# Two transformer layers: attention, then mixture-of-experts feed-forward, on 16 sequences

A Trainium2 kernel in raw Bass, and a series of changes to it. Each change is traced through the code, then its result is given.

The kernel keeps all tokens in `g.x` in SBUF and runs attention, a feed-forward layer, a second attention and a second feed-forward layer over them. Each feed-forward layer works through 8 chunks of 512 tokens, and each step has 9 slots, one for each of 8 routed experts and a last one; `FF` names the slots of the per-chunk tasks. PE runs the gate, the spreading of gate values, and the up and down matmuls; ScalarE applies Silu and copies PSUM out, VectorE forms hidden values, gates and the residual, and GpSimd takes part of the low-order splits. PSUM is cut by hand into fixed banks: `T` for small turned tiles, `SB`, and pairs for `H1`, `H3` and `Y`. Semaphores wrapped in `Events` count finished instructions per chunk or sequence, and waits on those counts order the engines, also where one layer's steps run beside those of the next.

## The inputs

The reference program's inputs, by name, type and shape:

~~~text
L0_attn_a_x: float32 [16, 256, 128]
L0_attn_a_Wqkv: float32 [384, 128]
L0_attn_a_bqkv: float32 [384]
L0_attn_a_Wproj: float32 [128, 128]
L0_attn_a_bproj: float32 [128]
L0_attn_a_qn_w: float32 [8]
L0_attn_a_kn_w: float32 [8]
L0_attn_b_Wq: float32 [128, 128]
L0_attn_b_Wk: float32 [128, 128]
L0_attn_b_Wv: float32 [128, 128]
L0_attn_b_Wo: float32 [128, 128]
L0_attn_b_lambda_q1: float32 [8]
L0_attn_b_lambda_k1: float32 [8]
L0_attn_b_lambda_q2: float32 [8]
L0_attn_b_lambda_k2: float32 [8]
L0_ffn_gate_w: float32 [8, 128]
L0_ffn_w1: float32 [8, 128, 128]
L0_ffn_w2: float32 [8, 128, 128]
L0_ffn_w3: float32 [8, 128, 128]
L0_ffn_w1s: float32 [1, 128, 128]
L0_ffn_w2s: float32 [1, 128, 128]
L0_ffn_w3s: float32 [1, 128, 128]
~~~

## The kernel

This version passes the check below. Parts that the changes do not touch are left out, as marked.

~~~python
from contextlib import ExitStack
import numpy as np
import concourse.bass as bass
from concourse import mybir
F32 = mybir.dt.float32
F32R = mybir.dt.float32r
I32 = mybir.dt.int32
U32 = mybir.dt.uint32
ALU = mybir.AluOpType
ACT = mybir.ActivationFunctionType
AX = mybir.AxisListType
P = 128
NSEQ, SEQ, DIM = 16, 256, 128
NT = NSEQ * SEQ // P
HEADS = 16
HD = 8
LN_EPS = 1e-5
RMS_EPS_A = 1e-6
RMS_EPS_B = 1e-5
SCALE = 1.0 / float(np.sqrt(HD))
LAMBDA_INIT = 0.8 - 0.6 * float(np.exp(-0.3))
E = 8
NCH, CH = 8, 512
UNITS = 16
class Events:
    def __init__(self, ctx, nc, name, per):
        self.make = lambda: ctx.enter_context(nc.semaphore(name))
        self.taken = None
        self.per = per
    @property
    def sem(self):
        if self.taken is None:
            self.taken = self.make()
        return self.taken
    def upto(self, n, j=None):
        value = (n * self.per + (self.per if j is None else j)).at
        return max(value, 0) if isinstance(value, int) else value
class Step:
    def __init__(self, register, turns, offset):
        self.register, self.turns, self.offset = register, turns, offset
    def __add__(self, x):
        return Step(self.register, self.turns, self.offset + x)
    def __sub__(self, x):
        return self + -x
    def __mul__(self, x):
        return Step(self.register, self.turns * x, self.offset * x)
    @property
    def at(self):
        if self.register is None:
            return self.offset
        return self.register * self.turns + self.offset if self.offset else self.register * self.turns
class Shared:
    pass
def bc(ap, shape):
    return ap.broadcast_to(shape)
def setup(nc, ctx, g, d):
# ... lines 57 to 85 left out
    PARTS = 4
    W = NT // PARTS
    x_loaded = [ctx.enter_context(nc.semaphore(f"setup_x_loaded{i}")) for i in range(PARTS)]
    small_loaded = ctx.enter_context(nc.semaphore("setup_small_loaded"))
    g.late_loaded = ctx.enter_context(nc.semaphore("setup_late_loaded"))
    g.late_count = 16 * len(late_loads)
    zeroed = ctx.enter_context(nc.semaphore("setup_zeroed"))
    dve_step = ctx.enter_context(nc.semaphore("setup_dve_step"))
    var_ready = ctx.enter_context(nc.semaphore("setup_var_ready"))
    dev_ready = ctx.enter_context(nc.semaphore("setup_dev_ready"))
    dots_ready = ctx.enter_context(nc.semaphore("setup_dots_ready"))
    lam_ready = ctx.enter_context(nc.semaphore("setup_lam_ready"))
    stat = ctx.enter_context(nc.sbuf_tensor("setup_stat", [P, NT, 6], F32))
    mv = ctx.enter_context(nc.sbuf_tensor("setup_mv", [P, NT, 2], F32))
    tiny = ctx.enter_context(nc.sbuf_tensor("setup_tiny", [P, 64], F32))
    with nc.Block() as block:
        @block.sync
        def _(sp):
            for i in range(PARTS):
                sp.dma_start(g.x[:, i * W:(i + 1) * W, :], x_view[:, i * W:(i + 1) * W, :]).then_inc(x_loaded[i], 16)
            for out, in_ in late_loads:
                sp.dma_start(out, in_).then_inc(g.late_loaded, 16)
# ... lines 108 to 129 left out
            def step(ins):
                count[0] += 1
                ins.then_inc(dve_step, 1)
                dve.wait_ge(dve_step, count[0])
# ... lines 134 to 158 left out
STAGE_A = {"norm": 3, "xb": 3, "xt": 2, "qkv": 2, "xt_sb": 2, "qkv_sb": 2, "square": 2, "sums": 2, "newton": 2,
           "operands": 2, "lo": 2, "v": 1, "kt": 1, "qp": 1, "kt_sb": 1, "qp_sb": 1, "otr": -1, "atr": -1, "pj": -1,
           "tokens": -1, "at_sb": -1, "residual": -1, "rstd": -1}
AT_A = {
# ... lines 163 to 167 left out
def attention_a(nc, ctx, g, psum):
    AT = AT_A
    VW, NB, EH = 8, 4, 2
    NEX = HEADS // EH
# ... lines 172 to 175 left out
    def ev(name, per):
        return Events(ctx, nc, f"a_{name}", per)
# ... lines 178 to 184 left out
    def bank(i):
        return psum[:, 512 * i:512 * i + 512]
    S = [bank(i) for i in range(4)]
    PV = bank(4)[:, 0:SEQ]
    QK, XB, OB = bank(5), bank(6), bank(7)
# ... lines 190 to 201 left out
    def due(task, part, h, k):
        return [STAGE_A[task] - late for late in (0, 1)
                if AT[task][part] == h + HEADS * late and 0 <= k + STAGE_A[task] - late < NSEQ]
    def tensor(pe):
        def turn(dst, src):
            for q in range(4):
                ins = pe.transpose(dst[:, q * P:(q + 1) * P], src[:, q * P:(q + 1) * P], g.identity[:])
            return ins
# ... lines 210 to 244 left out
            def q_turn(m, km, c):
                if c == 0:
                    pe.wait_ge(kt_sb.sem, kt_sb.upto(m))
                else:
                    pe.wait_ge(qp_sb.sem, qp_sb.upto(m, 1))
                turn(QK, qs[:, km % 2, c]).then_inc(qp_mm.sem, 1)
            def x_turn(m, km):
                pe.wait_ge(xn_sb.sem, xn_sb.upto(m))
                pe.wait_ge(qkv_sb.sem, qkv_sb.upto(m - 1))
                for c in range(2):
                    ins = pe.transpose(XB[:, c * P:(c + 1) * P], xn[:, km % 2, c, :], g.identity[:])
                ins.then_inc(xt_mm.sem, 1)
            def project(m, km, c):
                pe.wait_ge(xt_sb.sem, xt_sb.upto(m))
                pe.wait_ge(qkv_sb.sem, qkv_sb.upto(m, c))
                pe.matmul(XB[:, 0:3 * P], xt[:, c * P:(c + 1) * P], wqkv[:],
                          start=True, stop=True).then_inc(qkv_mm.sem, 1)
# ... lines 262 to 269 left out
            def a_turn(m, km):
                pe.wait_ge(otr_used.sem, otr_used.upto(m))
                for c in range(2):
                    ins = pe.transpose(OB[:, c * P:(c + 1) * P], an[:, c, :], g.identity[:])
                ins.then_inc(atr_mm.sem, 1)
            def out_project(m, km):
                pe.wait_ge(at_sb.sem, at_sb.upto(m))
                for c in range(2):
                    ins = pe.matmul(OB[:, c * P:(c + 1) * P], at[:, c * P:(c + 1) * P], wout[:],
                                    start=True, stop=True)
                ins.then_inc(pj_mm.sem, 1)
# ... lines 281 to 305 left out
    def scalar(act):
        def four(ap):
            return ap.rearrange("p (q t) -> p q t", q=4)
        def body(n, k, part=range(HEADS)):
# ... lines 310 to 320 left out
            for h in part:
# ... lines 322 to 340 left out
                for off in due("at_sb", 0, h, k):
                    m, km = n + off, k + off
                    act.wait_ge(atr_mm.sem, atr_mm.upto(m))
                    act.activation(at[:], OB[:, 0:SEQ], ACT.Copy).then_inc(at_sb.sem, 1)
        return body
    def gpsimd(pool):
        def body(n, k, part=range(HEADS)):
# ... lines 348 to 352 left out
            for h in part:
                for off in due("xb", 0, h, k):
                    m = n + off
                    pool.wait_ge(xn_sb.sem, xn_sb.upto(m))
                    pool.tensor_tensor(X2[:, m.at, :].rearrange("p (c d) -> p c d", c=2),
                                       X2[:, m.at, :].rearrange("p (c d) -> p c d", c=2),
                                       bc(g.bproj[:].unsqueeze(1), [P, 2, DIM]), ALU.add).then_inc(xb_sb.sem, 1)
                for off in due("newton", 0, h, k):
                    m = n + off
# ... lines 362 to 384 left out
    def vector(dve):
        def body(n, k, part=range(HEADS)):
            att, out = 0 <= k < NSEQ, 0 <= k - 1 < NSEQ
            def normalise(m, km):
                dve.wait_ge(xt_mm.sem, xt_mm.upto(m - 2))
                for c in range(2):
                    dve.tensor_scalar(xn[:, km % 2, c, :], g.x[:, ((m) * 2 + c).at, :],
                                      pair_of(mean, m, c), pair_of(rstd, m, c),
                                      ALU.subtract, ALU.mult).then_inc(xn_sb.sem, 1)
            def split(m, km, i, dst):
                d4 = dst[:, km % 2, :, :].rearrange("p c (h s d) -> p (c h) s d", s=4, d=HD)
                o = d4[:, :, 0:2, :] if i == 0 else d4[:, :, 0:3:2, :]
                src = qh[:, i, :].rearrange("p (h d) -> p h d", d=HD).unsqueeze(2)
                dve.tensor_copy(o.bitcast(F32R), bc(src, [P, 32, 2, HD])).then_inc(hi_sb.sem, 1)
# ... lines 399 to 413 left out
            def first_guess(m):
# ... lines 415 to 417 left out
                dve.tensor_reduce(ss[:], sq[:].rearrange("p (h d) -> p h d", d=HD),
                                  AX.X, ALU.add).then_inc(ss_sb.sem, 1)
                dve.wait_ge(ss_sb.sem, ss_sb.upto(m))
                dve.tensor_scalar(g.s_v[:], ss[:], 1.0 / HD, RMS_EPS_A, ALU.mult, ALU.add
# ... lines 422 to 427 left out
                dve.tensor_scalar(y[:].bitcast(I32), g.s_i[:], -1.0, float(0x5F3759DF),
                                  ALU.mult, ALU.add).then_inc(seed.sem, 1)
            def tokens(m, km, c):
                dve.wait_ge(otr_mm.sem, otr_mm.upto(m, c + 1))
# ... lines 432 to 435 left out
                dve.tensor_tensor(an[:, c, :].rearrange("p (h d) -> p h d", d=HD), o3[:, :, 0:VW],
                                  bc(rs[:].unsqueeze(2), [P, HEADS, VW]),
                                  ALU.mult).then_inc(otr_used.sem, 1)
            def residual(m):
                dve.wait_ge(pj_mm.sem, pj_mm.upto(m))
                dve.wait_ge(xb_sb.sem, xb_sb.upto(m))
                dve.tensor_tensor(X2[:, (m).at, :], OB[:, 0:SEQ], X2[:, (m).at, :],
                                  ALU.add).then_inc(x_sb.sem, 1)
                dve.wait_ge(x_sb.sem, x_sb.upto(m))
                dve.wait_ge(rstd_sb.sem, rstd_sb.upto(m - 1))
                dve.memset(g.s_pad[:, 3:4], 0.0)
                for c in range(2):
                    ins = dve.bn_stats(g.s_bn[:, c, :], g.x[:, (m * 2 + c).at, :])
                ins.then_inc(bn_sb.sem, 1)
                dve.wait_ge(bn_sb.sem, bn_sb.upto(m))
                dve.memset(g.s_pad[:, 3:4], 0.0)
                for c in range(2):
                    ins = dve.bn_aggr(g.s_mv[:, c, :], g.s_bn[:, c, :])
                ins.then_inc(mv_sb.sem, 1)
                dve.wait_ge(mv_sb.sem, mv_sb.upto(m))
                dve.tensor_scalar(g.s_vare[:], g.s_mv[:, 0:2, 1], LN_EPS, None, ALU.add).then_inc(vare_sb.sem, 1)
                dve.tensor_copy(mean_next[:, :].rearrange("p (n c) -> p n c", c=2)[:, (m).at, :],
                                g.s_mv[:, 0:2, 0])
            def o_keep(m, km, q):
                dve.wait_ge(pv_mm.sem, pv_mm.upto(m, q + 1))
                if q == 0:
                    dve.wait_ge(otr_mm.sem, otr_mm.upto(m - 2))
                dve.tensor_copy(ot[:, km % 2, q, :], PV).then_inc(ot_sb.sem, 1)
# ... lines 464 to 468 left out
            for h in part:
# ... lines 470 to 478 left out
                for c in range(2):
                    for off in due("tokens", c, h, k):
                        tokens(n + off, k + off, c)
                    for off in due("qkv_sb", c, h, k):
# ... lines 483 to 486 left out
                        dve.tensor_tensor(qkv[:, km % 2, :, c, :],
                                          XB[:, 0:3 * P].rearrange("p (a d) -> p a d", a=3),
                                          g.bqkv[:].rearrange("p (a d) -> p a d", a=3),
                                          ALU.add).then_inc(qkv_sb.sem, 1)
                    for off in due("qp_sb", c, h, k):
                        m, km = n + off, k + off
# ... lines 493 to 510 left out
def pair_of(ap, n, c):
    return ap[:, :].rearrange("p (n c) -> p n c", c=2)[:, n.at, c:c + 1]
STAGE_B = {"norm": 4, "xt": 3, "qkv": 3, "rot": 3, "sum": 2, "split": 2, "lo": 2, "kt": 2, "qp": 2, "max": 2, "v": 1,
           "qf": 1, "otr": -1, "tokens": -1, "sq2": -1, "mean": -1, "pow": -1, "head": -1, "atr": -1, "pj": -1,
           "residual": -1, "rstd": -1}
AT_B = {
# ... lines 517 to 521 left out
PAIRS = HEADS // 2
def attention_b(nc, ctx, g, psum, before):
    VW = 16
# ... lines 525 to 528 left out
    def ev(name, per):
        return Events(ctx, nc, f"b_{name}", per)
# ... lines 531 to 536 left out
    def bank(i):
        return psum[:, 512 * i:512 * i + 512]
    XB, QK, PV, OB = bank(0), bank(1), bank(6)[:, 0:SEQ], bank(7)
    M, S = psum[:, 1024:2048], psum[:, 2048:3072]
# ... lines 541 to 552 left out
    def due(task, part, h, k):
        return [STAGE_B[task] - late for late in (0, 1)
                if AT_B[task][part] == h + HEADS * late and 0 <= k + STAGE_B[task] - late < NSEQ]
    def half(ap, p):
        return ap[:, 2 * p:2 * p + 2, :].rearrange("p q t -> p (q t)")
    def tensor(pe):
        def turn(src, p):
            for q in range(2):
                for c in range(2):
                    ins = pe.transpose(QK[:, (2 * q + c) * P:(2 * q + c + 1) * P],
                                       src[:, c, (2 * p + q) * P:(2 * p + q + 1) * P], g.identity[:])
            return ins
        def body(n, k, part=range(HEADS)):
            att, out = 0 <= k < NSEQ, 0 <= k - 1 < NSEQ
            def score_waits(i):
                if i == 0:
                    pe.wait_ge(kt_sb.sem, kt_sb.upto(n))
                if i % 4 == 0:
                    pe.wait_ge(qf_sb.sem, qf_sb.upto(n, i // 4 + 1))
                pe.wait_ge(ex_sb.sem, ex_sb.upto(n, i))
            def scores(i, c):
                for j in range(2):
                    q, r, o = i // 2, 32 * (2 * (i % 2) + j), 512 * j + SEQ * c
                    ins = pe.matmul(S[:, o:o + SEQ], kt[r:r + 32, k % 2, q, c * P:(c + 1) * P],
                                    qt[r:r + 32, k % 2, q, :], start=True, stop=True)
                return ins
            def max_waits(m, km, i):
                if km == 0 and i == 0:
                    pe.wait_ge(before.h_sb.sem, before.h_sb.upto(Step(None, 0, NCH - 1)))
                if i % 4 == 0:
                    pe.wait_ge(kt_sb.sem, kt_sb.upto(m, i // 4 + 1))
# ... lines 584 to 603 left out
            def k_turn(m, km, p):
                if p == 1:
                    pe.wait_ge(qp_sb.sem, qp_sb.upto(m))
                else:
# ... lines 608 to 610 left out
                    else:
                        pe.wait_ge(before.xe_sb.sem, before.xe_sb.upto(Step(None, 0, NCH - 1)))
                turn(ks[:, km % 2], p).then_inc(kt_mm.sem, 1)
            def q_turn(m, km, p):
# ... lines 615 to 631 left out
            def x_turn(m, km):
                pe.wait_ge(xn_sb.sem, xn_sb.upto(m))
                if km == 0:
                    pe.wait_ge(before.st_sb.sem, before.st_sb.upto(Step(None, 0, NCH - 1)))
                else:
                    pe.wait_ge(qkv_sb.sem, qkv_sb.upto(m - 1))
                for c in range(2):
                    ins = pe.transpose(XB[:, c * P:(c + 1) * P], xn[:, km % 2, c, :], g.identity[:])
                ins.then_inc(xt_mm.sem, 1)
            def project(m, km, c):
# ... lines 642 to 645 left out
                pe.matmul(XB[:, 0:3 * P], xt[:, c * P:(c + 1) * P], wqkv[:],
                          start=True, stop=True).then_inc(qkv_mm.sem, 1)
            def o_turn(m, km, c):
                pe.wait_ge(ot_sb.sem, ot_sb.upto(m))
                pe.wait_ge(x_sb.sem, x_sb.upto(m - 1))
                pe.wait_ge(otr_used.sem, otr_used.upto(m, c))
                for q in range(4):
# ... lines 653 to 706 left out
    def scalar(act):
        def body(n, k, part=range(HEADS)):
# ... lines 709 to 717 left out
            def o_keep(m, km, q):
                act.wait_ge(pv_mm.sem, pv_mm.upto(m, q + 1))
                if q == 0:
                    act.wait_ge(otr_mm.sem, otr_mm.upto(m - 2))
                act.activation(ot[:, km % 2, q, :], PV, ACT.Copy).then_inc(ot_sb.sem, 1)
            for h in part:
                if att and h % 2 == 0:
# ... lines 725 to 730 left out
                for p in range(2):
                    for off in due("qf", p, h, k):
                        m, km = n + off, k + off
                        act.wait_ge(qf_mm.sem, qf_mm.upto(m, p + 1))
                        act.activation(half(qt[:, km % 2], p), QK, ACT.Copy).then_inc(qf_sb.sem, 1)
                    for off in due("kt", p, h, k):
                        m, km = n + off, k + off
                        act.wait_ge(kt_mm.sem, kt_mm.upto(m, p + 1))
                        act.activation(half(kt[:, km % 2], p), QK, ACT.Copy).then_inc(kt_sb.sem, 1)
                    for off in due("qp", p, h, k):
                        m, km = n + off, k + off
                        act.wait_ge(qp_mm.sem, qp_mm.upto(m, p + 1))
                        act.wait_ge(mx_mm.sem, mx_mm.upto(m - 1, 4 * p + 4))
                        act.activation(half(qp, p), QK, ACT.Copy).then_inc(qp_sb.sem, 1)
                for off in due("xt", 0, h, k):
                    m, km = n + off, k + off
                    act.wait_ge(xt_mm.sem, xt_mm.upto(m))
                    act.wait_ge(qkv_mm.sem, qkv_mm.upto(m - 1))
                    act.activation(xt[:], XB[:, 0:SEQ], ACT.Copy).then_inc(xt_sb.sem, 1)
                for c in range(2):
                    for off in due("qkv", c, h, k):
# ... lines 752 to 755 left out
                        act.activation(qkv[:, km % 2, :, c, :],
                                       XB[:, 0:3 * P].rearrange("p (a d) -> p a d", a=3),
                                       ACT.Copy).then_inc(qkv_sb.sem, 1)
                for off in due("v", 0, h, k):
                    m, km = n + off, k + off
                    act.wait_ge(pv_mm.sem, pv_mm.upto(m - 2))
                    act.wait_ge(qkv_sb.sem, qkv_sb.upto(m))
                    act.activation(v1[:, km % 2, :, 0:8, 0:VW],
                                   qkv[:, km % 2, 2, :, :].rearrange("p c (h d) -> p c h d", d=VW),
                                   ACT.Copy).then_inc(v_sb.sem, 1)
                for off in due("atr", 0, h, k):
                    m, km = n + off, k + off
                    act.wait_ge(atr_mm.sem, atr_mm.upto(m))
                    act.activation(at[:], OB[:, 0:SEQ], ACT.Copy).then_inc(at_sb.sem, 1)
        return body
    def gpsimd(pool):
        def body(n, k, part=range(HEADS)):
            for h in part:
                for off in due("sum", 0, h, k):
# ... lines 775 to 777 left out
                    pool.tensor_tensor(qh[:].rearrange("p a d -> p (a d)"), g.s_rot[:, 0, :],
                                       g.s_rot[:, 1, :], ALU.add).then_inc(qh_sb.sem, 1)
                for i, (dst, s) in enumerate(((qs, 2), (ks, 1))):
                    for off in due("lo", i, h, k):
# ... lines 782 to 812 left out
    def vector(dve):
        def body(n, k, part=range(HEADS)):
# ... lines 815 to 819 left out
            def maxima(m, km, i):
# ... lines 821 to 823 left out
                dve.tensor_reduce(o[:, r:r + 2, 2 * p:2 * p + 2, 24:25].bitcast(F32R),
                                  M.rearrange("p (r j s) -> p r j s", r=2, j=2),
                                  AX.X, ALU.max, negate=True).then_inc(mx_sb.sem, 1)
            def normalise(m, km):
                if km < 3:
# ... lines 829 to 844 left out
            def tokens(m, c):
# ... lines 846 to 858 left out
                dve.tensor_tensor(a2[:, c, :].rearrange("p (h d) -> p h d", d=VW),
                                  t4[:, :, 0, :], t4[:, :, 1, :], ALU.add).then_inc(a2_sb.sem, 1)
            def mean_square(m):
                dve.wait_ge(sq2_sb.sem, sq2_sb.upto(m))
                dve.tensor_reduce(g.s_ms2[:], g.s_sq2[:].rearrange("p (h d) -> p h d", d=16),
                                  AX.X, ALU.add).then_inc(ms_sb.sem, 1)
                dve.wait_ge(ms_sb.sem, ms_sb.upto(m))
                dve.wait_ge(inv2_sb.sem, inv2_sb.upto(m - 1))
                f = (1.0 - LAMBDA_INIT) ** -2
                dve.tensor_scalar(g.s_var2[:], g.s_ms2[:], f / 16, f * RMS_EPS_B,
                                  ALU.mult, ALU.add).then_inc(var_sb.sem, 1)
            def head_norm(m):
                dve.wait_ge(inv2_sb.sem, inv2_sb.upto(m))
                dve.wait_ge(atr_mm.sem, atr_mm.upto(m - 1))
                dve.tensor_tensor(an[:].rearrange("p c (h d) -> p (c h) d", d=16),
                                  a2[:].rearrange("p c (h d) -> p (c h) d", d=16),
                                  bc(g.s_inv2[:].unsqueeze(2), [P, 16, 16]), ALU.mult).then_inc(an_sb.sem, 1)
            def residual(m):
                dve.wait_ge(pj_mm.sem, pj_mm.upto(m))
                dve.tensor_tensor(X2[:, (m).at, :], OB[:, 0:SEQ], X2[:, (m).at, :],
                                  ALU.add).then_inc(x_sb.sem, 1)
                dve.wait_ge(x_sb.sem, x_sb.upto(m))
                dve.wait_ge(rstd_sb.sem, rstd_sb.upto(m - 1))
                dve.memset(g.s_pad[:, 3:4], 0.0)
                for c in range(2):
                    ins = dve.bn_stats(g.s_bn[:, c, :], g.x[:, (m * 2 + c).at, :])
                ins.then_inc(bn_sb.sem, 1)
                dve.wait_ge(bn_sb.sem, bn_sb.upto(m))
                dve.memset(g.s_pad[:, 3:4], 0.0)
                for c in range(2):
                    ins = dve.bn_aggr(g.s_mv[:, c, :], g.s_bn[:, c, :])
                ins.then_inc(mv_sb.sem, 1)
                dve.wait_ge(mv_sb.sem, mv_sb.upto(m))
                dve.tensor_scalar(g.s_vare[:], g.s_mv[:, 0:2, 1], LN_EPS, None, ALU.add).then_inc(vare_sb.sem, 1)
                dve.tensor_copy(mean_next[:, :].rearrange("p (n c) -> p n c", c=2)[:, (m).at, :],
                                g.s_mv[:, 0:2, 0])
# ... lines 895 to 911 left out
                    head_norm(n + off)
                for off in due("residual", 0, h, k):
                    residual(n + off)
        return body
    layer = Shared()
    layer.tensor, layer.scalar, layer.gpsimd, layer.vector = tensor, scalar, gpsimd, vector
    layer.ex_sb, layer.qkv_sb, layer.qf_sb, layer.mx_sb, layer.ot_sb = ex_sb, qkv_sb, qf_sb, mx_sb, ot_sb
    layer.rstd_sb = rstd_sb
    return layer
LOW_ON_DVE = (2, 5, 6, 7)
BESIDE = {-3: (0, 0, 0, 0, 1, 1, 1, 2, 2, 2, 3, 3, 3, 4, 4, 4),
          -2: (4, 5, 5, 5, 6, 6, 6, 6, 7, 7, 7, 8, 8, 8, 8, 8)}
SLOT_AT = (0, 2, 3, 6, 9, 9, 12, 14, 15)
FF = {
    "norm": 8, "x_turn": 0, "xt_sb": 0, "logits": 1, "best": 1, "pow": (2, 2, 2, 2), "gates": 5, "s_turn": 6,
    "st_sb": 6, "residual": 0, "rstd": 0,
}
def feed_forward(nc, ctx, g, tag, psum, before, out=None):
    first = tag == "f"
    mean, rstd = (g.mean[1], g.rstd[1]) if first else (g.mean[3], g.rstd[3])
    mean_next, rstd_next = g.mean[2], g.rstd[2]
    X4 = g.x[:, :, :].rearrange("p (n c) d -> p n (c d)", c=4)
    xn, xt, st, ssp = g.f_xn, g.f_xt, g.f_st, g.f_ss
    xe, xe_hi, xe_lo = g.f_xe, g.f_xe_hi, g.f_xe_lo
    T, SB = psum[:, 0:512], psum[:, 512:1024]
    H1 = [psum[:, 1024:1536], psum[:, 1536:2048]]
    H3 = [psum[:, 2048:2560], psum[:, 2560:3072]]
    Y = [psum[:, 3072:3584], psum[:, 3584:4096]]
    NE = E + 1
    last = Step(None, 0, NSEQ - 1)
    PIECES = 4
    def ev(name, per):
        return Events(ctx, nc, f"{tag}_{name}", per)
    xn_sb, xt_mm, xt_sb, lg_mm, lg_sb = ev("xn_sb", 4), ev("xt_mm", 1), ev("xt_sb", 1), ev("lg_mm", 1), ev("lg_sb", 1)
    top_sb, idx_sb, ix_sb, sh_sb, pw_sb = ev("top_sb", 1), ev("idx_sb", 1), ev("ix_sb", 1), ev("sh_sb", 1), ev("pw_sb", PIECES)
    gs_sb, m_sb, sc_sb, hi_sb, lo_sb = ev("gs_sb", 2), ev("m_sb", 3), ev("sc_sb", 2), ev("hi_sb", 1), ev("lo_sb", 1)
    st_mm, st_sb = ev("st_mm", 1), ev("st_sb", 1)
    sb_mm, xe_sb, xe_hi_sb = ev("sb_mm", E), ev("xe_sb", E), ev("xe_hi_sb", NE)
    xe_lo_pool, xe_lo_dve = ev("xe_lo_pool", NE - len(LOW_ON_DVE)), ev("xe_lo_dve", len(LOW_ON_DVE))
    h1_mm, h3_mm, g_sb, h_sb = ev("h1_mm", NE), ev("h3_mm", NE), ev("g_sb", NE), ev("h_sb", NE)
    y_mm, x_sb = ev("y_mm", NE), ev("x_sb", 1)
    bn_sb, mv_sb, vare_sb, rstd_sb = ev("bn_sb", 1), ev("mv_sb", 1), ev("vare_sb", 1), ev("rstd_sb", 1)
    stored = ctx.enter_context(nc.semaphore(f"{tag}_stored"))
    def ahead(n, k, e, by):
        if e + by < NE:
            return [(n, k, e + by)] if 0 <= k < NCH else []
        return [(n + 1, k + 1, e + by - NE)] if 0 <= k + 1 < NCH else []
    def ring(e):
        return e % 4 if e < E else 4
    def low_of(e):
        on_dve = e in LOW_ON_DVE
        return (xe_lo_dve if on_dve else xe_lo_pool,
                sum((x in LOW_ON_DVE) == on_dve for x in range(e + 1)))
    def tensor(pe):
        def body(n, k, part=range(E + 1)):
            run, gate = 0 <= k < NCH, 0 <= k + 1 < NCH
            def spread(m, km, e):
                if e == 0:
                    pe.wait_ge(st_sb.sem, st_sb.upto(m))
                    pe.wait_ge(xe_sb.sem, xe_sb.upto(m - 1))
                else:
                    pe.wait_ge(xe_sb.sem, xe_sb.upto(m, e))
                pe.matmul(SB, g.select[:, e, :], st[:, km % 2, :],
                          start=True, stop=True).then_inc(sb_mm.sem, 1)
            def thrice(dst, w_hi, w_lo, x_hi, x_lo):
                pe.matmul(dst, w_hi, x_hi, start=True, stop=False)
                pe.matmul(dst, w_lo, x_hi, start=False, stop=False)
                return pe.matmul(dst, w_hi, x_lo, start=False, stop=True)
# ... lines 980 to 984 left out
                x_hi, x_lo = xe_hi[:, ring(e), :], xe_lo[:, ring(e), :]
                q = (e + km) % 2
                if e >= 2:
                    pe.wait_ge(g_sb.sem, g_sb.upto(m, e - 1))
                elif km > 0:
                    pe.wait_ge(g_sb.sem, g_sb.upto(m - 1, 8 + e))
                thrice(H1[q], g.w1_hi[:, e, :], g.w1_lo[:, e, :], x_hi, x_lo).then_inc(h1_mm.sem, 1)
                if e >= 2:
                    pe.wait_ge(h_sb.sem, h_sb.upto(m, e - 1))
                elif km > 0:
                    pe.wait_ge(h_sb.sem, h_sb.upto(m - 1, 8 + e))
                thrice(H3[q], g.w3_hi[:, e, :], g.w3_lo[:, e, :], x_hi, x_lo).then_inc(h3_mm.sem, 1)
            def down(e):
                pe.wait_ge(h_sb.sem, h_sb.upto(n, e + 1))
                if e == 0:
                    pe.wait_ge(x_sb.sem, x_sb.upto(n - 2))
                q = (e + k) % 2
                for t in range(4):
                    ins = pe.matmul(Y[k % 2][:, t * P:(t + 1) * P], g.f_h[:, q, t * P:(t + 1) * P],
                                    g.w2[:, e, :], start=(e == 0 and t == 0), stop=(e == NE - 1 and t == 3),
                                    skip_group_check=True)
                ins.then_inc(y_mm.sem, 1)
            def x_turn():
                if k == -1:
                    pe.wait_ge(before.ex_sb.sem, before.ex_sb.upto(last))
                    pe.wait_ge(before.qkv_sb.sem, before.qkv_sb.upto(last))
                    if not first:
                        pe.wait_ge(before.qf_sb.sem, before.qf_sb.upto(last))
                        pe.wait_ge(before.mx_sb.sem, before.mx_sb.upto(last))
                pe.wait_ge(xn_sb.sem, xn_sb.upto(n + 1))
                pe.wait_ge(st_sb.sem, st_sb.upto(n))
                for t in range(4):
                    ins = pe.transpose(T[:, t * P:(t + 1) * P], xn[:, t, :], g.identity[:])
                ins.then_inc(xt_mm.sem, 1)
            def logits():
                pe.wait_ge(xt_sb.sem, xt_sb.upto(n + 1))
                for t in range(4):
                    ins = pe.matmul(T[:, t * E:(t + 1) * E], xt[:, (k + 1) % 2, t * P:(t + 1) * P], g.gate[:],
                                    start=True, stop=True)
                ins.then_inc(lg_mm.sem, 1)
            def s_turn():
                pe.wait_ge(lo_sb.sem, lo_sb.upto(n + 1))
                for t in range(4):
                    ins = pe.transpose(T[:, t * P:(t + 1) * P], ssp[:, t, :], g.identity[:])
                ins.then_inc(st_mm.sem, 1)
            for e in part:
                for m, km, next_e in ahead(n, k, e, 1):
                    up(m, km, next_e)
                for m, km, next_e in ahead(n, k, e, 3):
                    if next_e not in (0, E):
                        spread(m, km, next_e)
                if gate and e == FF["x_turn"]:
                    x_turn()
                if gate and e == FF["logits"]:
                    logits()
                if gate and e == FF["s_turn"]:
                    s_turn()
                if run:
                    down(e)
                for m, km, next_e in ahead(n, k, e, 3):
                    if next_e == 0:
                        spread(m, km, next_e)
        return body
    def scalar(act):
        def body(n, k, part=range(E + 1)):
            run, gate = 0 <= k < NCH, 0 <= k + 1 < NCH
            def silu(m, km, e):
                act.wait_ge(h1_mm.sem, h1_mm.upto(m, e + 1))
                if e >= 2:
                    act.wait_ge(h_sb.sem, h_sb.upto(m, e - 1))
                elif km > 0:
                    act.wait_ge(h_sb.sem, h_sb.upto(m - 1, 8 + e))
                q = (e + km) % 2
                act.activation(g.f_g[:, q, :], H1[q], ACT.Silu).then_inc(g_sb.sem, 1)
            def high(m, km, e):
                if e < E:
                    act.wait_ge(xe_sb.sem, xe_sb.upto(m, e + 1))
                    src = xe[:, e % 2, :]
                else:
                    act.wait_ge(xt_sb.sem, xt_sb.upto(m))
                    src = xt[:, km % 2, :]
                if 4 <= e < E:
                    act.wait_ge(h3_mm.sem, h3_mm.upto(m, e - 3))
                elif km > 0:
                    act.wait_ge(h3_mm.sem, h3_mm.upto(m - 1, e + 5 if e < E else NE))
                act.activation(xe_hi[:, ring(e), :], src, ACT.Copy).then_inc(xe_hi_sb.sem, 1)
            for e in part:
                for m, km, next_e in ahead(n, k, e, 1):
                    silu(m, km, next_e)
                if k == -1 and e == FF["best"]:
                    act.wait_ge(sh_sb.sem, sh_sb.upto(n + 1))
                    act.activation(g.f_p[:], g.f_sh[:], ACT.Exp).then_inc(pw_sb.sem, PIECES)
                if gate and e == FF["st_sb"]:
                    act.wait_ge(st_mm.sem, st_mm.upto(n + 1))
                    act.activation(st[:, (k + 1) % 2, :], T, ACT.Copy).then_inc(st_sb.sem, 1)
                for m, km, next_e in ahead(n, k, e, 3):
                    high(m, km, next_e)
                if gate and e == FF["xt_sb"]:
                    act.wait_ge(xt_mm.sem, xt_mm.upto(n + 1))
                    if k > 0:
                        act.wait_ge(xe_lo_pool.sem, xe_lo_pool.upto(n - 1))
                    act.activation(xt[:, (k + 1) % 2, :], T, ACT.Copy).then_inc(xt_sb.sem, 1)
        return body
    def gpsimd(pool):
        def body(n, k, part=range(E + 1)):
            gate = 0 <= k + 1 < NCH
            def low(m, km, e):
                src = xe[:, e % 2, :] if e < E else xt[:, km % 2, :]
                pool.wait_ge(xe_hi_sb.sem, xe_hi_sb.upto(m, e + 1))
                pool.tensor_tensor(xe_lo[:, ring(e), :], src, xe_hi[:, ring(e), :],
                                   ALU.subtract).then_inc(xe_lo_pool.sem, 1)
# ... lines 1096 to 1112 left out
    def vector(dve):
        def body(n, k, part=range(E + 1)):
# ... lines 1115 to 1124 left out
            def low_part(e):
                dve.wait_ge(xe_hi_sb.sem, xe_hi_sb.upto(n, e + 1))
                dve.tensor_tensor(xe_lo[:, ring(e), :], xe[:, e % 2, :], xe_hi[:, ring(e), :],
                                  ALU.subtract).then_inc(xe_lo_dve.sem, 1)
            def hidden(m, km, e):
                dve.wait_ge(g_sb.sem, g_sb.upto(m, e + 1))
                dve.wait_ge(h3_mm.sem, h3_mm.upto(m, e + 1))
                if e >= 2:
                    dve.wait_ge(y_mm.sem, y_mm.upto(m, e - 1))
                elif km > 0:
                    dve.wait_ge(y_mm.sem, y_mm.upto(m - 1, 8 + e))
                q = (e + km) % 2
                dve.tensor_tensor(g.f_h[:, q, :], H3[q], g.f_g[:, q, :], ALU.mult).then_inc(h_sb.sem, 1)
            def normalise(m):
                if k == -1:
# ... lines 1140 to 1147 left out
            def best():
                dve.wait_ge(lg_mm.sem, lg_mm.upto(n + 1))
                dve.tensor_copy(g.f_lg[:], T[:, 0:4 * E]).then_inc(lg_sb.sem, 1)
                dve.wait_ge(lg_sb.sem, lg_sb.upto(n + 1))
                dve.memset(g.s_pad[:, 0:1], 0.0)
                for t in range(4):
# ... lines 1154 to 1169 left out
                dve.wait_ge(m_sb.sem, m_sb.upto(n + 1, 2))
                dve.tensor_tensor(g.f_m[:, 0, :, :], g.f_m[:, 0, :, :], g.f_m[:, 1, :, :], ALU.add).then_inc(m_sb.sem, 1)
            def gates():
                dve.wait_ge(pw_sb.sem, pw_sb.upto(n + 1))
                p3 = g.f_p[:].rearrange("p (t e) -> p t e", e=E)
                dve.tensor_reduce(g.f_sum[:], p3, AX.X, ALU.add).then_inc(gs_sb.sem, 1)
                dve.wait_ge(gs_sb.sem, gs_sb.upto(n + 1, 1))
                dve.reciprocal(g.f_rs[:], g.f_sum[:]).then_inc(gs_sb.sem, 1)
                dve.wait_ge(m_sb.sem, m_sb.upto(n + 1))
                dve.tensor_tensor(g.f_m[:, 1, :, :], p3, g.f_m[:, 0, :, :], ALU.mult).then_inc(sc_sb.sem, 1)
                dve.wait_ge(gs_sb.sem, gs_sb.upto(n + 1))
                dve.wait_ge(sc_sb.sem, sc_sb.upto(n + 1, 1))
                dve.tensor_tensor(g.f_m[:, 0, :, :], g.f_m[:, 1, :, :],
                                             bc(g.f_rs[:].unsqueeze(2), [P, 4, E]), ALU.mult).then_inc(sc_sb.sem, 1)
                dve.wait_ge(sc_sb.sem, sc_sb.upto(n + 1))
                dve.wait_ge(st_mm.sem, st_mm.upto(n))
                dve.tensor_copy(ssp[:, :, 0:E].bitcast(F32R), g.f_m[:, 0, :, :]).then_inc(hi_sb.sem, 1)
                dve.wait_ge(hi_sb.sem, hi_sb.upto(n + 1))
                dve.tensor_tensor(ssp[:, :, E:2 * E], g.f_m[:, 0, :, :], ssp[:, :, 0:E], ALU.subtract).then_inc(lo_sb.sem, 1)
            def residual(n, k):
                dve.wait_ge(y_mm.sem, y_mm.upto(n))
                dve.tensor_tensor(X4[:, n.at, :], Y[k % 2], X4[:, n.at, :], ALU.add).then_inc(x_sb.sem, 1)
                if first:
                    dve.wait_ge(x_sb.sem, x_sb.upto(n))
                    dve.wait_ge(rstd_sb.sem, rstd_sb.upto(n - 1))
                    dve.memset(g.s_pad[:, 3:4], 0.0)
                    for c in range(4):
                        ins = dve.bn_stats(g.f_bn[:, c, :], g.x[:, (n * 4 + c).at, :])
                    ins.then_inc(bn_sb.sem, 1)
                    dve.wait_ge(bn_sb.sem, bn_sb.upto(n))
                    dve.memset(g.s_pad[:, 3:4], 0.0)
                    for c in range(4):
                        ins = dve.bn_aggr(g.s_mv[:, c, :], g.f_bn[:, c, :])
                    ins.then_inc(mv_sb.sem, 1)
                    dve.wait_ge(mv_sb.sem, mv_sb.upto(n))
                    dve.tensor_scalar(g.f_vare[:], g.s_mv[:, :, 1], LN_EPS, None, ALU.add).then_inc(vare_sb.sem, 1)
                    dve.tensor_copy(mean_next[:, :].rearrange("p (n c) -> p n c", c=4)[:, n.at, :],
                                    g.s_mv[:, :, 0])
# ... lines 1208 to 1226 left out
    def sync(sp):
        view = out.rearrange("(n s) (c p) d -> n p (s c) d", s=2, p=P)
        with sp.Fori(0, NCH) as n:
            sp.wait_ge(x_sb.sem, x_sb.upto(Step(n, 1, 0)))
            sp.dma_start(view[n], g.x[:, :, :].rearrange("p (n c) d -> p n c d", c=4)[:, n, :, :]
                         ).then_inc(stored, 16)
        sp.wait_ge(stored, 16 * NCH)
    layer = Shared()
    layer.tensor, layer.scalar, layer.gpsimd, layer.vector, layer.sync = tensor, scalar, gpsimd, vector, sync
# ... lines 1236 to 1265 left out
def program(nc, d, out):
    with ExitStack() as ctx:
        g = Shared()
        def sb(name, shape, dt=F32):
            return ctx.enter_context(nc.sbuf_tensor(name, shape, dt))
# ... lines 1271 to 1289 left out
        g.s_qkv, g.s_qh = sb("s_qkv", [P, 2, 3, 2, P]), sb("s_qh", [P, 2, 256])
        g.s_qs, g.s_ks = sb("s_qs", [P, 2, 2, 512]), sb("s_ks", [P, 2, 2, 512])
        g.s_v1 = sb("s_v1", [P, 2, 2, HEADS, 32])
        g.s_kt, g.s_qt = sb("s_kt", [P, 2, 4, SEQ], F32R), sb("s_qt", [P, 2, 4, SEQ], F32R)
        g.s_qp = sb("s_qp", [P, 4, SEQ], F32R)
        g.s_probs = sb("s_probs", [P, 8, 2, SEQ])
        g.s_ot, g.s_an, g.s_at = sb("s_ot", [P, 2, 4, SEQ]), sb("s_an", [P, 2, DIM]), sb("s_at", [P, SEQ])
        g.s_sq, g.s_ss, g.s_vh = sb("s_sq", [P, 512]), sb("s_ss", [P, 64]), sb("s_vh", [P, 64])
        g.s_v, g.s_i, g.s_y, g.s_yt = sb("s_v", [P, 64]), sb("s_i", [P, 64], I32), sb("s_y", [P, 64]), sb("s_yt", [P, 64])
        g.s_rs, g.s_tv, g.s_a2 = sb("s_rs", [P, HEADS]), sb("s_tv", [P, 256]), sb("s_a2", [P, 2, DIM])
        g.s_rot, g.s_pad = sb("s_rot", [P, 2, 512]), sb("s_pad", [P, 4])
        g.s_sq2, g.s_ms2, g.s_var2, g.s_inv2 = (sb(x, [P, w]) for x, w in (
            ("s_sq2", 256), ("s_ms2", 16), ("s_var2", 16), ("s_inv2", 16)))
        g.s_bn, g.s_vare = sb("s_bn", [P, 2, 6]), sb("s_vare", [P, 2])
        g.f_xn, g.f_xt = sb("f_xn", [P, 4, DIM]), sb("f_xt", [P, 2, CH])
        g.f_ss, g.f_st = sb("f_ss", [P, 4, P]), sb("f_st", [P, 2, CH], F32R)
        g.f_xe, g.f_g, g.f_h = (sb(x, [P, 2, CH]) for x in ("f_xe", "f_g", "f_h"))
        g.f_xe_hi, g.f_xe_lo = sb("f_xe_hi", [P, 5, CH], F32R), sb("f_xe_lo", [P, 5, CH], F32R)
        g.f_lg, g.f_sh, g.f_p = (sb(x, [P, 4 * E]) for x in ("f_lg", "f_sh", "f_p"))
        g.f_top, g.f_idx, g.f_ix = sb("f_top", [P, 4, E]), sb("f_idx", [P, 4, E], U32), sb("f_ix", [P, 4, 2])
        g.f_m, g.f_sum, g.f_rs = sb("f_m", [P, 2, 4, E]), sb("f_sum", [P, 4]), sb("f_rs", [P, 4])
        g.f_bn, g.f_vare = sb("f_bn", [P, 4, 6]), sb("f_vare", [P, 4])
        psum = ctx.enter_context(nc.psum_tensor("psum", [P, 4096], F32))
        setup(nc, ctx, g, d)
        a = attention_a(nc, ctx, g, psum)
        f = feed_forward(nc, ctx, g, "f", psum, a)
        b = attention_b(nc, ctx, g, psum, f)
        h = feed_forward(nc, ctx, g, "h", psum, b, out)
        for layer, following, first in ((a, f, -3), (b, h, -1)):
            with nc.Block() as block:
                @block.tensor
                def _(pe):
                    attention_steps(pe, layer.tensor(pe), first, following.tensor(pe))
                @block.scalar
                def _(act):
                    attention_steps(act, layer.scalar(act), first, following.scalar(act))
                @block.gpsimd
                def _(pool):
                    attention_steps(pool, layer.gpsimd(pool), first, following.gpsimd(pool))
                @block.vector
                def _(dve):
                    attention_steps(dve, layer.vector(dve), first, following.vector(dve))
# ... lines 1332 to 1334 left out
                def _(pe):
                    feed_forward_steps(pe, following.tensor(pe), after and after.tensor(pe))
                @block.scalar
                def _(act):
                    feed_forward_steps(act, following.scalar(act), after and after.scalar(act))
                @block.gpsimd
                def _(pool):
                    feed_forward_steps(pool, following.gpsimd(pool), after and after.gpsimd(pool))
                @block.vector
                def _(dve):
                    feed_forward_steps(dve, following.vector(dve), after and after.vector(dve))
                if following is h:
                    @block.sync
                    def _(sp):
                        h.sync(sp)
def constants():
# ... lines 1351 to 1355 left out
    iota = np.tile(np.arange(E, dtype=np.float32), (P, 1))
# ... lines 1357 to 1363 left out
    def table(f):
        both = np.stack([f * scale * HD ** -0.5, f / scale])
        both = np.tile(both.reshape(2, 2, P, 1, HD), (1, 1, 1, HEADS, 1))
        return np.ascontiguousarray(both.transpose(2, 0, 1, 3, 4).reshape(P, 512).astype(np.float32))
    return {"identity": identity, "select": select, "iota": iota,
            "rope_cos": table(np.cos(freqs)), "rope_sin": table(np.sin(freqs) * sign)}
def kernel(**inputs):
    import concourse.bacc as bacc
    from concourse.bass_utils import run_bass_kernel_spmd
    def get(name):
        return np.asarray(inputs[name])
# ... lines 1375 to 1388 left out
    for name, array in arrays.items():
        array = np.ascontiguousarray(array)
        given[f"in_{name}"] = array
        d[name] = nc.dram_tensor(f"in_{name}", array.shape, mybir.dt.from_np(array.dtype), kind="ExternalInput").ap()
    out = nc.dram_tensor("out_0", (NSEQ, SEQ, DIM), F32, kind="ExternalOutput").ap()
# ... lines 1394 to 1397 left out
~~~

## The check

Each version is built for the chip and then run in the instruction-level simulator with its race detector on. The run must end, and the outputs must be finite and agree with the reference within bounds. A version can fail by a data race (a PSUM bank conflict among them), a semaphore race, a deadlock, NaN or inf, wrong values, a read of memory that it has not written, or a refusal by the build. The simulator fills memory that was never written with NaN and refuses most reads of bytes that still belong to an earlier tile.

## Change 1, to the kernel above

This one passes the check and is taken as given; later changes start from it.

~~~diff
--- before.py
+++ after.py
@@ -924,7 +924,7 @@
 SLOT_AT = (0, 2, 3, 6, 9, 9, 12, 14, 15)
 FF = {
     "norm": 8, "x_turn": 0, "xt_sb": 0, "logits": 1, "best": 1, "pow": (2, 2, 2, 2), "gates": 5, "s_turn": 6,
-    "st_sb": 6, "residual": 0, "rstd": 0,
+    "st_sb": 6, "y_keep": 0, "y_turn": 3, "residual": 3, "rstd": 3,
 }
 def feed_forward(nc, ctx, g, tag, psum, before, out=None):
     first = tag == "f"
@@ -949,7 +949,7 @@
     sb_mm, xe_sb, xe_hi_sb = ev("sb_mm", E), ev("xe_sb", E), ev("xe_hi_sb", NE)
     xe_lo_pool, xe_lo_dve = ev("xe_lo_pool", NE - len(LOW_ON_DVE)), ev("xe_lo_dve", len(LOW_ON_DVE))
     h1_mm, h3_mm, g_sb, h_sb = ev("h1_mm", NE), ev("h3_mm", NE), ev("g_sb", NE), ev("h_sb", NE)
-    y_mm, x_sb = ev("y_mm", NE), ev("x_sb", 1)
+    y_mm, yk_sb, yt_mm, x_sb = ev("y_mm", NE), ev("yk_sb", 1), ev("yt_mm", 1), ev("x_sb", 1)
     bn_sb, mv_sb, vare_sb, rstd_sb = ev("bn_sb", 1), ev("mv_sb", 1), ev("vare_sb", 1), ev("rstd_sb", 1)
     stored = ctx.enter_context(nc.semaphore(f"{tag}_stored"))
     def ahead(n, k, e, by):
@@ -998,12 +998,13 @@
                 pe.wait_ge(h_sb.sem, h_sb.upto(n, e + 1))
                 if e == 0:
                     pe.wait_ge(x_sb.sem, x_sb.upto(n - 2))
-                q = (e + k) % 2
+                pe.matmul(Y[k % 2], g.w2[:, e, :], g.f_h[:, (e + k) % 2, :],
+                          start=(e == 0), stop=(e == NE - 1)).then_inc(y_mm.sem, 1)
+            def y_turn():
+                pe.wait_ge(yk_sb.sem, yk_sb.upto(n - 1))
                 for t in range(4):
-                    ins = pe.matmul(Y[k % 2][:, t * P:(t + 1) * P], g.f_h[:, q, t * P:(t + 1) * P],
-                                    g.w2[:, e, :], start=(e == 0 and t == 0), stop=(e == NE - 1 and t == 3),
-                                    skip_group_check=True)
-                ins.then_inc(y_mm.sem, 1)
+                    ins = pe.transpose(Y[(k - 1) % 2][:, t * P:(t + 1) * P], g.f_y[:, t * P:(t + 1) * P], g.identity[:])
+                ins.then_inc(yt_mm.sem, 1)
             def x_turn():
                 if k == -1:
                     pe.wait_ge(before.ex_sb.sem, before.ex_sb.upto(last))
@@ -1024,6 +1025,7 @@
                 ins.then_inc(lg_mm.sem, 1)
             def s_turn():
                 pe.wait_ge(lo_sb.sem, lo_sb.upto(n + 1))
+                pe.wait_ge(x_sb.sem, x_sb.upto(n - 1))
                 for t in range(4):
                     ins = pe.transpose(T[:, t * P:(t + 1) * P], ssp[:, t, :], g.identity[:])
                 ins.then_inc(st_mm.sem, 1)
@@ -1039,6 +1041,8 @@
                     logits()
                 if gate and e == FF["s_turn"]:
                     s_turn()
+                if 0 <= k - 1 < NCH and e == FF["y_turn"]:
+                    y_turn()
                 if run:
                     down(e)
                 for m, km, next_e in ahead(n, k, e, 3):
@@ -1077,6 +1081,10 @@
                 if gate and e == FF["st_sb"]:
                     act.wait_ge(st_mm.sem, st_mm.upto(n + 1))
                     act.activation(st[:, (k + 1) % 2, :], T, ACT.Copy).then_inc(st_sb.sem, 1)
+                if 0 <= k - 1 < NCH and e == FF["y_keep"]:
+                    act.wait_ge(y_mm.sem, y_mm.upto(n - 1))
+                    act.wait_ge(yt_mm.sem, yt_mm.upto(n - 2))
+                    act.activation(g.f_y, Y[(k - 1) % 2], ACT.Copy).then_inc(yk_sb.sem, 1)
                 for m, km, next_e in ahead(n, k, e, 3):
                     high(m, km, next_e)
                 if gate and e == FF["xt_sb"]:
@@ -1187,7 +1195,7 @@
                 dve.wait_ge(hi_sb.sem, hi_sb.upto(n + 1))
                 dve.tensor_tensor(ssp[:, :, E:2 * E], g.f_m[:, 0, :, :], ssp[:, :, 0:E], ALU.subtract).then_inc(lo_sb.sem, 1)
             def residual(n, k):
-                dve.wait_ge(y_mm.sem, y_mm.upto(n))
+                dve.wait_ge(yt_mm.sem, yt_mm.upto(n))
                 dve.tensor_tensor(X4[:, n.at, :], Y[k % 2], X4[:, n.at, :], ALU.add).then_inc(x_sb.sem, 1)
                 if first:
                     dve.wait_ge(x_sb.sem, x_sb.upto(n))
@@ -1302,6 +1310,7 @@
             ("s_sq2", 256), ("s_ms2", 16), ("s_var2", 16), ("s_inv2", 16)))
         g.s_bn, g.s_vare = sb("s_bn", [P, 2, 6]), sb("s_vare", [P, 2])
         g.f_xn, g.f_xt = sb("f_xn", [P, 4, DIM]), sb("f_xt", [P, 2, CH])
+        g.f_y = g.select_raw[:, 0:4, :].rearrange("p e n -> p (e n)")
         g.f_ss, g.f_st = sb("f_ss", [P, 4, P]), sb("f_st", [P, 2, CH], F32R)
         g.f_xe, g.f_g, g.f_h = (sb(x, [P, 2, CH]) for x in ("f_xe", "f_g", "f_h"))
         g.f_xe_hi, g.f_xe_lo = sb("f_xe_hi", [P, 5, CH], F32R), sb("f_xe_lo", [P, 5, CH], F32R)
~~~

## Change 2, on top of change 1

~~~diff
--- before.py
+++ after.py
@@ -1025,7 +1025,6 @@
                 ins.then_inc(lg_mm.sem, 1)
             def s_turn():
                 pe.wait_ge(lo_sb.sem, lo_sb.upto(n + 1))
-                pe.wait_ge(x_sb.sem, x_sb.upto(n - 1))
                 for t in range(4):
                     ins = pe.transpose(T[:, t * P:(t + 1) * P], ssp[:, t, :], g.identity[:])
                 ins.then_inc(st_mm.sem, 1)
@@ -1084,7 +1083,7 @@
                 if 0 <= k - 1 < NCH and e == FF["y_keep"]:
                     act.wait_ge(y_mm.sem, y_mm.upto(n - 1))
                     act.wait_ge(yt_mm.sem, yt_mm.upto(n - 2))
-                    act.activation(g.f_y, Y[(k - 1) % 2], ACT.Copy).then_inc(yk_sb.sem, 1)
+                    act.activation(g.f_y[:], Y[(k - 1) % 2], ACT.Copy).then_inc(yk_sb.sem, 1)
                 for m, km, next_e in ahead(n, k, e, 3):
                     high(m, km, next_e)
                 if gate and e == FF["xt_sb"]:
~~~

The change removes the `x_sb` wait from `s_turn` and writes the output of the `y_keep` activation as `g.f_y[:]` instead of `g.f_y`. Two things are to be checked: whether the remaining waits order `s_turn` after every earlier access to `T`, and whether `g.f_y[:]` names the same elements, in the same shape, as `g.f_y`.

`T` has two ScalarE readers, the copies counted by `xt_sb` and `st_sb`, and one VectorE reader, the copy of `T[:, 0:4 * E]` in `best`. On PE, `x_turn` waits `st_sb.upto(n)` and `logits` waits `xt_sb.upto(n + 1)`, both ahead of `s_turn`. `best` waits `lg_sb.upto(n + 1)` after its copy and only then issues the third `m_sb` increment; `gates` waits `m_sb.upto(n + 1)`, three per chunk, before the subtraction that increments `lo_sb`. So `lo_sb.upto(n + 1)` follows the last read of `T`. The removed wait counted `residual`, which reads `Y`, and `down` with `e == 0` keeps `x_sb.upto(n - 2)` for that bank.

`g.f_y` is the access pattern `g.select_raw[:, 0:4, :].rearrange("p e n -> p (e n)")`, with two dims. `y_turn` already indexes it as `g.f_y[:, t * P:(t + 1) * P]` for t = 0 to 3, columns 0 to 511. A bare `[:]` takes all of dim 0 and leaves dim 1 whole, so start, steps and counts stay the same, 128 × 512, the shape of `Y[(k - 1) % 2]`.

Verdict: it passes the check.

Result: the version passed the check.

## Change 3, on top of change 1

~~~diff
--- before.py
+++ after.py
@@ -997,13 +997,17 @@
             def down(e):
                 pe.wait_ge(h_sb.sem, h_sb.upto(n, e + 1))
                 if e == 0:
-                    pe.wait_ge(x_sb.sem, x_sb.upto(n - 2))
+                    pe.wait_ge(yk_sb.sem, yk_sb.upto(n - 2))
                 pe.matmul(Y[k % 2], g.w2[:, e, :], g.f_h[:, (e + k) % 2, :],
                           start=(e == 0), stop=(e == NE - 1)).then_inc(y_mm.sem, 1)
             def y_turn():
                 pe.wait_ge(yk_sb.sem, yk_sb.upto(n - 1))
+                if gate:
+                    pe.wait_ge(lg_sb.sem, lg_sb.upto(n + 1))
+                else:
+                    pe.wait_ge(x_sb.sem, x_sb.upto(n - 2))
                 for t in range(4):
-                    ins = pe.transpose(Y[(k - 1) % 2][:, t * P:(t + 1) * P], g.f_y[:, t * P:(t + 1) * P], g.identity[:])
+                    ins = pe.transpose(T[:, t * P:(t + 1) * P], g.f_y[:, t * P:(t + 1) * P], g.identity[:])
                 ins.then_inc(yt_mm.sem, 1)
             def x_turn():
                 if k == -1:
@@ -1196,7 +1200,7 @@
                 dve.tensor_tensor(ssp[:, :, E:2 * E], g.f_m[:, 0, :, :], ssp[:, :, 0:E], ALU.subtract).then_inc(lo_sb.sem, 1)
             def residual(n, k):
                 dve.wait_ge(yt_mm.sem, yt_mm.upto(n))
-                dve.tensor_tensor(X4[:, n.at, :], Y[k % 2], X4[:, n.at, :], ALU.add).then_inc(x_sb.sem, 1)
+                dve.tensor_tensor(X4[:, n.at, :], T, X4[:, n.at, :], ALU.add).then_inc(x_sb.sem, 1)
                 if first:
                     dve.wait_ge(x_sb.sem, x_sb.upto(n))
                     dve.wait_ge(rstd_sb.sem, rstd_sb.upto(n - 1))
~~~

The change places the transposes of `y_turn` in `T`, has `residual` read `T`, and makes the first `down` of a chunk wait on `yk_sb` instead of `x_sb`. Two things are to be checked: whether the waits around `y_turn` and `s_turn` separate the uses of `T` within a step, and whether `attention_b` uses `XB`, the same bank, only after the last `residual` has read it.

In a step with `gate`, `y_turn` waits `lg_sb.upto(n + 1)`, so the logits have been read out of `T`; `residual` waits `yt_mm`, reads `T` and increments `x_sb`; `s_turn` waits `x_sb.upto(n - 1)` before it writes. In steps 7 and 8 `y_turn` waits `x_sb.upto(n - 2)`, the previous read of `T` by `residual`, and `spread` in step 6 has already waited for the last `st_sb`. Inside the layer the uses are separated.

`T` is `psum[:, 0:512]`, and `XB` in `attention_b` is `bank(0)`, the same columns. `x_turn` there enters for sequence 0 on `before.st_sb.upto(Step(None, 0, NCH - 1))`, 8 increments, and the eighth comes from step 6, whose copy serves chunk `k + 1`. But `residual` reads chunk 6 from `T` in step 7 and chunk 7 in step 8, counted in `x_sb`, which this entry does not wait for.

`BESIDE` runs attention steps beside feed-forward slots, so `project` for sequence 0 can write `XB[:, 0:3 * P]` while VectorE still has chunk 6 to read from `T`, and no wait printed here orders the two. The Trainium skill's PSUM page makes this a collision on a chip too.

Verdict: it fails with a data race.

Result: the version failed with a data race.

~~~text
PsumBankConflict: PSUM bank conflict (core 0): DVE READ(psum) and the earlier PE WRITE(psum) both use PSUM bank 0, partitions 0-31, and nothing orders them: the earlier instruction is PE instruction #2202 and engine DVE is only synchronized with PE instructions through #2200. Two engines may not access one 2048-byte PSUM bank within the same 32-partition quadrant at the same time, reads included and whether or not their bytes overlap (here partitions 0-127 on PE and 0-127 on DVE): the bank is one single-ported RAM per partition and the hardware does not arbitrate. On trn2 the NEFF runs to completion and NRT reports TRAINIUM_NC_ERROR_TYPE_PSUM_COLLISION (NRT_EXEC_COMPLETED_WITH_ERR, code 1004), a colliding read can return corrupted data and a colliding Activation or DVE write is mostly dropped; measured for every pairing of a PE write, an Activation read or write and a DVE read or write in one block, clean across quadrants and across banks. Order the two with a semaphore wait, or put them on different banks. (neuron-cc's scheduler fences such pairs, in a pass concourse does not run; Tile serializes the accesses to each PSUM bank.)
[cut]
~~~

## Change 4, on top of change 1

~~~diff
--- before.py
+++ after.py
@@ -1025,7 +1025,6 @@
                 ins.then_inc(lg_mm.sem, 1)
             def s_turn():
                 pe.wait_ge(lo_sb.sem, lo_sb.upto(n + 1))
-                pe.wait_ge(x_sb.sem, x_sb.upto(n - 1))
                 for t in range(4):
                     ins = pe.transpose(T[:, t * P:(t + 1) * P], ssp[:, t, :], g.identity[:])
                 ins.then_inc(st_mm.sem, 1)
@@ -1195,7 +1194,7 @@
                 dve.wait_ge(hi_sb.sem, hi_sb.upto(n + 1))
                 dve.tensor_tensor(ssp[:, :, E:2 * E], g.f_m[:, 0, :, :], ssp[:, :, 0:E], ALU.subtract).then_inc(lo_sb.sem, 1)
             def residual(n, k):
-                dve.wait_ge(yt_mm.sem, yt_mm.upto(n))
+                dve.wait_ge(y_mm.sem, y_mm.upto(n))
                 dve.tensor_tensor(X4[:, n.at, :], Y[k % 2], X4[:, n.at, :], ALU.add).then_inc(x_sb.sem, 1)
                 if first:
                     dve.wait_ge(x_sb.sem, x_sb.upto(n))
~~~

The change removes the `x_sb` wait from `s_turn` and makes `residual` wait on `y_mm` instead of `yt_mm` before it adds `Y` to `X4`. Two things are to be checked: whether `lo_sb` alone orders `s_turn` after every earlier use of `T`, and whether `residual` is ordered after the transposes by which `y_turn` fills the bank it reads.

`best` waits `lg_sb.upto(n + 1)` after copying the logits out of `T`, then issues the third `m_sb` increment; `gates` waits for all three before it increments `lo_sb`. The ScalarE readers of `T` are covered on PE itself, by `st_sb.upto(n)` in `x_turn` and `xt_sb.upto(n + 1)` in `logits`. `s_turn` is ordered.

`y_mm` rises once per `down`, 9 per chunk, so for chunk 0 `y_mm.upto(n)` is 9, reached by the `down` in slot 8 of step 0. `y_turn` for that chunk comes in slot 3 of step 1, writes four 128-column transposes into `Y[0]` and increments only `yt_mm`. `residual`, also slot 3, now asks for 9 of `y_mm`, which predates all four. In that slot PE issues `up` for expert 4 before `y_turn`, so an `h3_mm` wait up to that expert does not reach the transposes either.

VectorE's read and PE's writes thus meet in one bank, unordered, a collision by the Trainium skill's PSUM page. A read ahead of the transposes would also add a feature-major chunk, but outputs are compared only at the end.

Verdict: it fails with a data race.

Result: the version failed with a data race.

~~~text
PsumBankConflict: PSUM bank conflict (core 0): DVE READ(psum) and the earlier PE WRITE(psum) both use PSUM bank 6, partitions 0-31, and nothing orders them: the earlier instruction is PE instruction #1683 and engine DVE is only synchronized with PE instructions through #1679. Two engines may not access one 2048-byte PSUM bank within the same 32-partition quadrant at the same time, reads included and whether or not their bytes overlap (here partitions 0-127 on PE and 0-127 on DVE): the bank is one single-ported RAM per partition and the hardware does not arbitrate. On trn2 the NEFF runs to completion and NRT reports TRAINIUM_NC_ERROR_TYPE_PSUM_COLLISION (NRT_EXEC_COMPLETED_WITH_ERR, code 1004), a colliding read can return corrupted data and a colliding Activation or DVE write is mostly dropped; measured for every pairing of a PE write, an Activation read or write and a DVE read or write in one block, clean across quadrants and across banks. Order the two with a semaphore wait, or put them on different banks. (neuron-cc's scheduler fences such pairs, in a pass concourse does not run; Tile serializes the accesses to each PSUM bank.)
[cut]
~~~
